# A change to a kernel

A Trainium2 kernel in raw Bass. Each change is traced through the code before it is run; then its result is given, and at the end why.

## The inputs

The reference program's inputs, by name, type and shape:

~~~text
L0_attn_u: float32 [2, 512, 256]
L0_attn_in_proj_kernel: float32 [256, 1288]
L0_attn_conv1d_weight: float32 [768, 4]
L0_attn_conv1d_bias: float32 [768]
L0_attn_dt_bias: float32 [8]
L0_attn_A_log: float32 [8]
L0_attn_D: float32 [8]
L0_attn_norm_weight: float32 [512]
L0_attn_out_proj_kernel: float32 [512, 256]
L0_ffn_in_gamma: float32 [256]
L0_ffn_in_beta: float32 [256]
L0_ffn_agg_w: float32 [256, 256]
L0_ffn_agg_b: float32 [256]
L0_ffn_pn_gamma: float32 [256]
L0_ffn_pn_beta: float32 [256]
L0_ffn_d1_w: float32 [256, 1024]
L0_ffn_d1_b: float32 [1024]
L0_ffn_d2_w: float32 [1024, 256]
L0_ffn_d2_b: float32 [256]
L0_ffn_bc_w: float32 [256, 256]
L0_ffn_bc_b: float32 [256]
L0_ffn_gate_w: float32 [256, 256]
L0_ffn_gate_b: float32 [256]
L0_ffn_out_gamma: float32 [256]
L0_ffn_out_beta: float32 [256]
~~~

## The kernel

This version passes the check below. Parts that the changes do not touch are left out, as marked.

~~~python
from contextlib import ExitStack
import concourse.bass as bass
from concourse import mybir
F32 = mybir.dt.float32
BF16 = mybir.dt.bfloat16
F32R = mybir.dt.float32r
AX = mybir.AxisListType
ALU = mybir.AluOpType
ACT = mybir.ActivationFunctionType
P = 128
def macaron_program(nc: bass.Bass, a, out):
    NB, L, D = a["u"].shape
    KT = D // P
    NT = NB * L // P
    NC = L // P
    DI, CW = a["out_proj"].shape[0], a["conv_w"].shape[1]
# ... lines 17 to 21 left out
    H = a["d1_w"].shape[1]
    HT = H // P
    STEPS = 4
    PAIRS = NT // 2
    LAST = [NC * (b + 1) - 1 for b in range(NB)]
    ORDER = LAST + [i for i in range(NT) if i not in LAST]
    EPS_LN, EPS_FFN = 1e-5, 1e-6
    with ExitStack() as ctx:
        def sb(name, shape, dt=F32):
            return ctx.enter_context(nc.sbuf_tensor(name, shape, dt))
# ... lines 32 to 37 left out
        bank = [x[:, :] for x in banks]
        x_sb = [sb(f"x{n}", [P, NT, D]) for n in range(3)]
# ... lines 40 to 47 left out
        yd = sb("yd", [P, 2, DI])
        ident = sb("ident", [P, P])
        ones = sb("ones", [P, P])
# ... lines 51 to 59 stand in the diff
        w_gate = sb("w_gate", [P, KT, D])
        w_agg = sb("w_agg", [P, KT, D])
        w_bc = sb("w_bc", [P, KT, D])
# ... lines 63 to 69 stand in the diff
        ROWS = [[("in_gamma", KT), ("in_beta", KT), ("agg_b", KT), ("pn_gamma", KT), ("pn_beta", KT)],
                [("d2_b", KT), ("d1_b", HT), ("norm_w", XT), ("conv_b", CT)]]
        row_at, n_rows = {}, [0, 0]
# ... lines 73 to 76 left out
        rows = [yd[0:n_rows[g], 0, g * P:(g + 1) * P] for g in range(2)]
        xl = yd[0:NB * KT, 0, 2 * P:3 * P]
        cols = [sb(f"cols{g}", [P, n_rows[g]]) for g in range(2)]
        def col(name):
            g, at, n = row_at[name]
            return cols[g][:, at:at + n]
# ... lines 83 to 111 left out
        xsq = sb("xsq", [P, KT, NB])
# ... lines 113 to 143 stand in the diff
        usq = flat_cv[:, 2 * DI:3 * DI]
        xc = sb("xc", [P, CT, NB * L])
# ... lines 146 to 152 stand in the diff
            return w[:, q % 2 * n:(q % 2 + 1) * n]
# ... lines 154 to 175 left out
        GT = sb("GT", [P, 2, P])
# ... lines 177 to 182 stand in the diff
        xdt = xw
        S_first = x_sb[0][:, :, :].rearrange("p t n -> p (t n)").rearrange("p (s n) -> p s n", n=DI)
# ... lines 185 to 188 left out
        ld_xl, ld_agg, ld_gate, ld_bc, ld_aff, ld_head, ld_in, ld_conv, ld_out = map(
            sem, "ld_xl ld_agg ld_gate ld_bc ld_aff ld_head ld_in ld_conv ld_out".split())
        ld_rows = [sem(f"ld_rows{g}") for g in range(2)]
        ld_x = [sem(f"ld_x{b}") for b in range(NB)]
        ld_d = [sem(n) for n in ("ld_d1_first", "ld_d1_second", "ld_d2_first", "ld_d2_second")]
        consts_zeroed, consts_done, gamma_ready, beta_ready, out_scaled = map(
            sem, "consts_zeroed consts_done gamma_ready beta_ready out_scaled".split())
        rows_T, cols_ready = map(sem, "rows_T cols_ready".split())
        bn_done, ag_done, ve_done, rstd_done, nb_done, nb_in_done, xn_first, xn_mamba, xn2_done, xnn_done = map(
            sem, "bn_done ag_done ve_done rstd_done nb_done nb_in_done xn_first xn_mamba xn2_done xnn_done".split())
        last_ve_done, last_rstd_done = map(sem, "last_ve_done last_rstd_done".split())
        xnT_ps, xnT_done, gate_ps, sg_done = map(sem, "xnT_ps xnT_done gate_ps sg_done".split())
        w_in_hi, w_in_lo, xnT_hi, xnT_lo = map(sem, "w_in_hi w_in_lo xnT_hi xnT_lo".split())
        xnT2_ps, xnT2_done, gate2_ps, sg2_done = map(sem, "xnT2_ps xnT2_done gate2_ps sg2_done".split())
# ... lines 203 to 221 stand in the diff
        xt_ps, xt_done, xdt_done, xw_done, xD_done, st_ps, Sd_done, S_done = map(
            sem, "xt_ps xt_done xdt_done xw_done xD_done st_ps Sd_done S_done".split())
        y_ps, yoff_ps, yo_done, yd_done, xo_done, u_done, ss_done, se_done, sr_done = map(
# ... lines 225 to 230 left out
        def as_row(v):
            return v.rearrange("(o n) -> o n", o=1)
        def every_partition(v):
            return as_row(v).to_broadcast([P, v.shape[0]])
        def all_of(n):
            return 16 * n
# ... lines 237 to 245 left out
        def offs(p):
            return sum(i % NC > 0 for i in ORDER[:p])
        THOUGHT_AT = NB + 1
# ... lines 249 to 258 stand in the diff
            for b in range(NB):
                sp.dma_start(x_sb[0][:, NC * b:NC * (b + 1), :], x_tiles[:, NC * b:NC * (b + 1), :]).then_inc(ld_x[b], 16)
            sp.dma_start(rows_gate_b, as_row(a["gate_b"]).to_broadcast([2, D])).then_inc(ld_gate, 16)
            sp.dma_start(gam[:, :], every_partition(a["out_gamma"])).then_inc(ld_aff, 16)
            sp.dma_start(bet[:, :], every_partition(a["out_beta"])).then_inc(ld_aff, 16)
            for n, name in enumerate(("dt_bias", "A_log", "D")):
# ... lines 265 to 272 stand in the diff
            for p, i in enumerate(ORDER):
                sp.wait_ge(x_done, NT + p + 1)
                sp.dma_start(out_tiles[:, i, :], x_sb[3][:, i, :]).then_inc(stored, 16)
# ... lines 276 to 284 stand in the diff
                               pattern=[[1, P]], channel_multiplier=-1).then_inc(consts_done, 1)
            pool.affine_select(out=after[:, :], in_=after[:, :], compare_op=ALU.is_gt, fill=0.0, base=0,
                               pattern=[[-1, P]], channel_multiplier=1).then_inc(consts_done, 1)
            def inv_root(dst, src, n):
                return pool.tensor_tensor(dst, src, mhalf[:, 0:1].to_broadcast([P, n]), ALU.pow)
            def ln_rstd(k):
                pool.wait_ge(ve_done, k + 1)
                n = slice(bn_before[k], bn_before[k + 1])
                inv_root(rstd[:, n], ve[:, n], len(LN_TILES[k])).then_inc(rstd_done, 1)
            def thought_rstd(n):
                pool.wait_ge(vs_done, n + 2)
                inv_root(rs[:, :], vs[:, :], NB).then_inc(rs_done, 1)
            def add_beta(x, part):
# ... lines 298 to 323 stand in the diff
                pool.tensor_tensor(o[:, pair, :], o[:, pair, :], xn[:, pair, :], ALU.add).then_inc(o_done, 1)
# ... lines 325 to 364 left out
                pool.tensor_scalar(w_out[:, t, :], w_out[:, t, :], col("norm_w")[:, t:t + 1], None, ALU.mult).then_inc(out_scaled, 1)
# ... lines 366 to 420 left out
            ln_rstd(OUT2 + 2)
# ... lines 422 to 434 stand in the diff
                dst, done = (xnT1, xnT_done) if r == 0 else (xnT[:, 0, :, :], xnT_hi)
                act.activation(dst[:, :, 2 * P * g:2 * P * (g + 1)], bank[n % 2].rearrange("p (t n) -> p t n", t=KT),
                               ACT.Copy).then_inc(done, 1)
            def gate(i):
                act.wait_ge(gate_ps, i + 1)
                act.activation(sg[:, i, :], bank[(2, 3, 6, 7)[i % 4]][:, 0:D], ACT.Tanh, scale=0.5).then_inc(sg_done, 1)
            def gelu(n):
                act.wait_ge(hb_done, NB * (n + 1))
                if n >= 1:
                    act.wait_ge(d2_ps, n)
                act.activation(Hh[:, :, 0, :], hb[:, :, :], ACT.Gelu).then_inc(gelu_done, 1)
# ... lines 446 to 452 left out
            def mid(q):
                act.wait_ge(w_left, 2 * (q + 1))
                act.activation(part(q, 1), w_rest[q], ACT.Copy).then_inc(w_mid, 1)
            def in_hi(t):
                act.wait_ge(ld_in, 16)
                act.activation(w_in[:, 0, t, :], raw_in[:, t, :], ACT.Copy).then_inc(w_in_hi, 1)
            def first_pair(g):
                at = bn_before[g]
                act.wait_ge(nb_in_done, g + 1)
# ... lines 462 to 495 stand in the diff
            for i in range(NC, NT):
                gate(i)
            def normalise_pair(g):
                at = bn_before[MAMBA[g]]
# ... lines 500 to 614 left out
        def _(pe):
# ... lines 616 to 636 left out
            def gate(i):
                if i == 0:
                    pe.wait_ge(ld_gate, all_of(2))
                if i >= 4:
                    pe.wait_ge(sg_done, i - 3)
                pe.wait_ge(xnT_done, i // 2 + 1)
                dst = bank[(2, 3, 6, 7)[i % 4]][:, 0:D]
                for t in range(KT):
                    pe.matmul(dst, xnT1[:, t, i * P:(i + 1) * P], w_gate[:, t, :], start=(t == 0), stop=False)
                if i == 0:
                    pe.wait_ge(ones_r_done, 1)
                    pe.wait_ge(gate_b_done, 2)
                pe.matmul(dst, ones_r[:, :], gate_b_parts[:, :], start=False, stop=True).then_inc(gate_ps, 1)
            def average(at, t, moving):
                return pe.matmul(bank[5][:, at:at + NB], avg[:, :], moving, start=(t == 0), stop=(t == KT - 1))
# ... lines 652 to 668 left out
            def thought_agg(f):
# ... lines 670 to 673 left out
                width = NB + 1 if f == 0 else NB
                for m in range(KT):
                    at = m * (NB + 1)
                    for t in range(KT):
                        last = pe.matmul(bank[4][:, at:at + width], w_agg[:, t, m * P:(m + 1) * P], xg[:, t, 0:width],
# ... lines 679 to 732 stand in the diff
                    for t in range(KT):
# ... lines 734 to 741 stand in the diff
                        for t in range(HT):
                            last = pe.matmul(bank[5][:, AT_DOWN + m * 3 * NB:AT_DOWN + (m + 1) * 3 * NB], w_d2[:, c, t, m * P:(m + 1) * P],
# ... lines 744 to 751 stand in the diff
                    for t in range(KT):
                        last = pe.matmul(bank[4][:, b * D:(b + 1) * D], th_rep[:, t, b, :], w_bc[:, t, :], start=False,
                                         stop=(b == NB - 1 and t == KT - 1))
                last.then_inc(bc_ps, 1)
# ... lines 756 to 777 stand in the diff
            turn(1, 0)
            turn(1, 1)
# ... lines 780 to 979 left out
        def _(dve):
# ... lines 981 to 995 left out
            def without_high(q, at, to):
                dve.wait_ge(w_hi, q + 1)
                if q < KT:
                    dve.scalar_tensor_tensor(out=w_rest[q][:, at:to], in0=raw[q][:, at:to], scalar=col("pn_gamma")[:, q:q + 1],
                                             in1=part(q, 0)[:, at:to], op0=ALU.mult, op1=ALU.subtract).then_inc(w_left, (to - at) // 512)
                else:
                    dve.tensor_tensor(w_rest[q][:, at:to], raw[q][:, at:to], part(q, 0)[:, at:to], ALU.subtract).then_inc(w_left, (to - at) // 512)
            def low(q, at, to):
                dve.wait_ge(w_mid, q + 1)
                dve.tensor_tensor(part(q, 2)[:, at:to], w_rest[q][:, at:to], part(q, 1)[:, at:to], ALU.subtract).then_inc(w_lo, (to - at) // 512)
# ... lines 1006 to 1009 left out
            over_t = lambda v: v.unsqueeze(1).to_broadcast([P, KT, NB])
            agg_out = bank[4][:, 0:KT * (NB + 1)].rearrange("p (t c) -> p t c", t=KT)
            def centring():
                dve.wait_ge(consts_done, 3)
# ... lines 1014 to 1019 stand in the diff
# ... lines 1020 to 1023 left out
                dve.tensor_tensor(xsq[:, :, :], xc_col[:, :, :], xc_col[:, :, :], ALU.mult).then_inc(xl_done, 1)
# ... lines 1025 to 1032 stand in the diff
                dve.tensor_copy(d2b[:, :, 0, :], wide(col("d2_b"))).then_inc(d2b_done, 1)
# ... lines 1034 to 1037 left out
            def first_thought():
                dve.wait_ge(agg_ps, 1)
                dve.tensor_tensor(c0[:, :], agg_out[:, :, NB], col("agg_b"), ALU.add).then_inc(c0_done, 1)
                dve.wait_ge(c0_done, 1)
                dve.wait_ge(rs_done, 1)
# ... lines 1043 to 1121 stand in the diff
                    dve.scalar_tensor_tensor(out=c1b[:, :, b], in0=gW[:, :], scalar=nmrs[:, b:b + 1], in1=c1[:, :], op0=ALU.mult,
# ... lines 1123 to 1131 stand in the diff
                                             op1=ALU.add).then_inc(hb_done, 1)
# ... lines 1133 to 1139 stand in the diff
                dve.wait_ge(d2_ps, n + 1)
                dve.tensor_reduce(T[:, :, 0, :], bank[5][:, AT_DOWN:AT_DOWN + KT * 3 * NB].rearrange("p (t c b) -> p t b c", t=KT, c=3),
# ... lines 1142 to 1149 stand in the diff
            def gated(i):
                b = i // NC
                dve.scalar_tensor_tensor(out=o[:, i, :], in0=sg[:, i, :], scalar=1.0, in1=bank[4][:, b * D:(b + 1) * D],
                                         op0=ALU.add, op1=ALU.mult).then_inc(ob_done, 1)
            def out_centred(k):
                for n, i in enumerate(LN_TILES[k]):
                    dve.scalar_tensor_tensor(out=o[:, i, :], in0=o[:, i, :], scalar=mv[:, bn_before[k] + n, 0:1], in1=gam[:, :],
                                             op0=ALU.subtract, op1=ALU.mult).then_inc(og_done, 1)
            def out_added(f, before, k):
# ... lines 1159 to 1165 stand in the diff
            tiles_of = lambda t: lambda n, i: t[:, i, :]
            x = x_sb[0]
            def first_bn(i):
                dve.wait_ge(ld_x[i // NC], 16)
                dve.bn_stats(bn[:, i, :], x[:, i, :]).then_inc(bn_done, 1)
            def first_ve(g):
                for i in PAIR[g]:
                    dve.wait_ge(bn_done, i + 1)
                    dve.bn_aggr(mv[:, i, :], bn[:, i, :]).then_inc(ag_done, 1)
                dve.wait_ge(ag_done, 2 * g + 2)
                dve.tensor_scalar(ve[:, 2 * g:2 * g + 2], mv[:, 2 * g:2 * g + 2, 1], EPS_LN, None, ALU.add).then_inc(ve_done, 1)
            def first_bias(g):
                dve.wait_ge(rstd_done, g + 1)
                dve.scalar_tensor_tensor(out=nb_in[:, 2 * g:2 * g + 2], in0=mv[:, 2 * g:2 * g + 2, 0], scalar=-1.0, in1=rstd[:, 2 * g:2 * g + 2],
                                         op0=ALU.mult, op1=ALU.mult).then_inc(nb_in_done, 1)
# ... lines 1181 to 1252 stand in the diff
                    dve.wait_ge(sg_done, i + 1)
# ... lines 1254 to 1259 left out
            def mamba_bias(g):
                at = bn_before[MAMBA[g]]
# ... lines 1262 to 1264 left out
            dve.wait_ge(gamma_ready, 1)
# ... lines 1266 to 1271 stand in the diff
            out_stats(1)
# ... lines 1273 to 1413 left out
            for p in range(NT):
# ... lines 1415 to 1421 stand in the diff
                    masked(p + 1)
# ... lines 1423 to 1456 left out
                    dve.tensor_tensor(xg[:, :, 0:NB], bank[5][:, AT_IN:AT_IN + KT * NB].rearrange("p (t b) -> p t b", t=KT), wide(col("in_gamma")),
                                      ALU.mult).then_inc(xg_done, 1)
# ... lines 1459 to 1513 left out
~~~

## The check

Each version is built for the chip and then run in the instruction-level simulator with its race detector on. The run must end, and the outputs must be finite and agree with the reference within bounds. A version can fail by a data race, a semaphore race, a deadlock, NaN or inf, wrong values, a read of memory that it has not written, or a refusal by the build. The simulator fills memory that was never written with NaN and refuses most reads of bytes that still belong to an earlier tile.

## Change 1, to the kernel above

~~~diff
--- before.py
+++ after.py
@@ -51,9 +51,8 @@
         avg = sb("avg", [P, P])
         tri = sb("tri", [P, P])
         after_r = sb("after_r", [P, P], F32R)
-        ones_r = sb("ones_r", [2, P], F32R)
+        ones_r = sb("ones_r", [P, P], F32R)
         mhalf = sb("mhalf", [P, 1])
-        half_row = sb("half_row", [1, P])
         NI = a["in_proj"].shape[1]
         w_in = sb("w_in", [P, 2, KT, NI], F32R)
         w_out = sb("w_out", [P, XT, D])
@@ -63,7 +62,7 @@
         w_d1 = sb("w_d1", [P, 3, KT, H], BF16)
         w_d2 = sb("w_d2", [P, 3, HT, D], BF16)
         conv_w = sb("conv_w", [P, CT, CW])
-        gate_b_parts = sb("gate_b_parts", [2, D], F32R)
+        gate_b_parts = sb("gate_b_parts", [P, D], F32R)
         gam = sb("gam", [P, D])
         bet = sb("bet", [P, D])
         head_par = sb("head_par", [P, 3, NH])
@@ -113,31 +112,28 @@
         xg = sb("xg", [P, KT, NB + 1])
         c0 = sb("c0", [P, KT])
         th = sb("th", [P, NB, KT, NB])
-        tg = sb("tg", [P, KT, NB + 2])
-        dc = sb("dc", [P, KT, NB])
-        dcb = sb("dcb", [P, KT, NB])
-        sq = sb("sq", [P, KT, NB])
-        T = sb("T", [P, KT, 4, NB])
+        T = sb("T", [P, KT, 7, NB])
         Hh = sb("Hh", [P, HT, 3, NB])
         d2b = sb("d2b", [P, KT, 3, NB])
         def high(t):
             return t.bitcast(BF16)[:, :, :, 1::2]
         T_high, H_high, d2b_high = high(T[:, :, :, :]), high(Hh[:, :, :, :]), high(d2b[:, :, :, :])
         ident_b = sb("ident_b", [P, P], BF16)
-        centre = sb("centre", [P, 2, P], BF16)
+        centre = sb("centre", [P, 3, P], BF16)
         mu = sb("mu", [P, 2, NB])
         m2 = sb("m2", [P, NB])
-        dmean = sb("dmean", [P, NB])
+        moments = sb("moments", [P, 2, NB])
         vs = sb("vs", [P, NB])
         rs = sb("rs", [P, NB])
         nmrs = sb("nmrs", [P, NB])
         gW = sb("gW", [P, HT])
         c1 = sb("c1", [P, HT])
+        c1_half = sb("c1_half", [P, HT])
         c1b = sb("c1b", [P, HT, NB])
         hs = sb("hs", [P, HT, NB])
         hb = sb("hb", [P, HT, NB])
         warm = sb("warm", [P, 1])
-        row_bc_b = sb("row_bc_b", [1, NB, D])
+        bc_b_parts = sb("bc_b_parts", [P, D], F32R)
         cv = sb("cv", [P, 3, L])
         flat_cv = cv[:, :, :].rearrange("p t n -> p (t n)")
         uT = flat_cv[:, 0:2 * DI].rearrange("p (s t n) -> p s t n", s=2, n=P)
@@ -146,7 +142,7 @@
         flat_xc = xc[:, :, :].rearrange("p t n -> p (t n)")
         raw = [flat_xc[:, q * KT * H // 2:(q + 1) * KT * H // 2] for q in range(4)]
         xnT1 = flat_xc[:, 2 * KT * H:2 * KT * H + KT * NT * P].rearrange("p (t n) -> p t n", t=KT)
-        AT_IN, AT_MEAN, AT_VAR, AT_DOWN = 0, 8, 12, 32
+        AT_IN, AT_MEAN, AT_VAR, AT_DOWN, HW = 0, 8, 24, 32, 8
         def part(q, c):
             w = (w_d1, w_d2)[q // 2][:, c, :, :].rearrange("p t n -> p (t n)")
             n = KT * H // 2
@@ -177,6 +173,8 @@
         Bt = sb("Bt", [P, 2, P])
         after = GT[:, 0, :]
         rows_gate_b = Bt[0:2, :, :].rearrange("o a p -> o (a p)")
+        rows_bc_b = yd[0:2, 1, 0:D]
+        bc_b_low = yd[0:2, 1, D:2 * D]
         xt = sb("xt", [P, NT, DI])
         w_rest = [xt[:, 2 * q:2 * q + 2, :].rearrange("p t n -> p (t n)") for q in range(4)]
         xw = sb("xw", [P, 2, DI])
@@ -203,19 +201,19 @@
         w_hi, w_left, w_mid, w_lo = map(sem, "w_hi w_left w_mid w_lo".split())
         centre_done, d2b_done, warm_done = map(sem, "centre_done d2b_done warm_done".split())
         xl_ps, xl_done, beta_in_done, xg_done = map(sem, "xl_ps xl_done beta_in_done xg_done".split())
-        last_ps, last_done, agg_ps, c0_done, th0_done, tg_done, mean0_ps, mu_done, dc_done, dcb_done, sq0_done, var0_ps = map(
-            sem, "last_ps last_done agg_ps c0_done th0_done tg_done mean0_ps mu_done dc_done dcb_done sq0_done var0_ps".split())
-        th_done, sq_done, t_left, t_lo, mean_ps, m2_done, vs_done, rs_done, nmrs_done, c1b_done = map(
-            sem, "th_done sq_done t_left t_lo mean_ps m2_done vs_done rs_done nmrs_done c1b_done".split())
-        gW_done, c1_done, h_ps, hs_done, hb_done, gelu_done, h_left, h_lo = map(
-            sem, "gW_done c1_done h_ps hs_done hb_done gelu_done h_left h_lo".split())
-        d2_ps, rep_done, bc_ps = map(sem, "d2_ps rep_done bc_ps".split())
-        ob_done, o_done, og_done, xb_done, x_done = map(sem, "ob_done o_done og_done xb_done x_done".split())
+        last_ps, agg_ps, c0_done, th0_done, mean0_ps, mu_done = map(
+            sem, "last_ps agg_ps c0_done th0_done mean0_ps mu_done".split())
+        th_done, sq_done, sq_left, sq_lo, t_left, t_lo, mean_ps, moments_done, m2_done, vs_done, rs_done, nmrs_done, c1b_done = map(
+            sem, "th_done sq_done sq_left sq_lo t_left t_lo mean_ps moments_done m2_done vs_done rs_done nmrs_done c1b_done".split())
+        c1_ps, gW_done, c1_done, h_ps, hs_done, hb_done, gelu_done, h_left, h_lo = map(
+            sem, "c1_ps gW_done c1_done h_ps hs_done hb_done gelu_done h_left h_lo".split())
+        d2_ps, rep_done, bc_ps, bc_b_done = map(sem, "d2_ps rep_done bc_ps bc_b_done".split())
+        ob_done, o_done, og_done, xb_first, xb_done, x_done = map(sem, "ob_done o_done og_done xb_first xb_done x_done".split())
         dt_ps, dt_v, dt_n, dt_e, dt_l, dt_done, ea_done, dA_done, cs_ps, cs_done, rest_done, exps_done, wd_done = map(
             sem, "dt_ps dt_v dt_n dt_e dt_l dt_done ea_done dA_done cs_ps cs_done rest_done exps_done wd_done".split())
         proj_ps, tap0_done, conv_done, xc_done, z_ps, sz_done = map(
             sem, "proj_ps tap0_done conv_done xc_done z_ps sz_done".split())
-        ones_r_done, gate_b_done = map(sem, "ones_r_done gate_b_done".split())
+        ones_r_done, gate_b_done, rows_zeroed = map(sem, "ones_r_done gate_b_done rows_zeroed".split())
         after_done, dA_hi, dA_lo, R_lo_first, R_lo_done = map(sem, "after_done dA_hi dA_lo R_lo_first R_lo_done".split())
         R_done, seg_ready, E_done, M_done, G_ps, GT_done, Bt_ps, Bt_done = map(
             sem, "R_done seg_ready E_done M_done G_ps GT_done Bt_ps Bt_done".split())
@@ -249,10 +247,15 @@
         STEP_AT = {THOUGHT_AT + 1 + s: s for s in range(STEPS)}
         @block.sync
         def _(sp):
+            def load_rows(g, names):
+                for name in names:
+                    _, at, n = row_at[name]
+                    sp.dma_start(rows[g][at:at + n, :], a[name].rearrange("(t p) -> t p", p=P)).then_inc(ld_rows[g], 16)
             for b in range(NB):
                 sp.dma_start(xl[b * KT:(b + 1) * KT, :], a["u"][b, L - 1, :].rearrange("(t p) -> t p", p=P)).then_inc(ld_xl, 16)
-            for t in range(KT):
-                sp.dma_start(raw[t], a["d1_w"][t * P:(t + 1) * P, :]).then_inc(ld_d[t], 16)
+            load_rows(0, ("in_gamma", "in_beta", "agg_b"))
+            sp.dma_start(w_agg[:, :, :], a["agg_w"].rearrange("(t p) n -> p t n", p=P)).then_inc(ld_agg, 16)
+            load_rows(1, ("d2_b", "d1_b", "norm_w", "conv_b"))
             for h in range(2):
                 rows_of = a["d2_w"][h * H // 2:(h + 1) * H // 2, :]
                 sp.dma_start(raw[2 + h].rearrange("p (t n) -> p t n", n=D), rows_of.rearrange("(t p) n -> p t n", p=P)).then_inc(ld_d[2 + h], 16)
@@ -265,8 +268,7 @@
                 sp.dma_start(head_par[:, n, :], every_partition(a[name])).then_inc(ld_head, 16)
             sp.dma_start(conv_w[:, :, :], a["conv_w"].rearrange("(t p) k -> p t k", p=P)).then_inc(ld_conv, 16)
             sp.dma_start(w_gate[:, :, :], a["gate_w"].rearrange("(t p) n -> p t n", p=P)).then_inc(ld_gate, 16)
-            for b in range(NB):
-                sp.dma_start(row_bc_b[:, b, :], as_row(a["bc_b"])).then_inc(ld_bc, 16)
+            sp.dma_start(rows_bc_b, as_row(a["bc_b"]).to_broadcast([2, D])).then_inc(ld_bc, 16)
             sp.dma_start(w_bc[:, :, :], a["bc_w"].rearrange("(t p) n -> p t n", p=P)).then_inc(ld_bc, 16)
             sp.dma_start(raw_in, a["in_proj"].rearrange("(t p) n -> p t n", p=P)).then_inc(ld_in, 16)
             sp.dma_start(w_out[:, :, :], a["out_proj"].rearrange("(t p) n -> p t n", p=P)).then_inc(ld_out, 16)
@@ -276,9 +278,12 @@
             sp.wait_ge(stored, all_of(NT))
         @block.gpsimd
         def _(pool):
-            for t, v in ((ident, 0.0), (ones, 1.0), (avg, 1.0 / D), (tri, 1.0), (after, 1.0), (mhalf, -0.5), (half_row, 0.5)):
+            for t, v in ((ident, 0.0), (ones, 1.0), (avg, 1.0 / D), (tri, 1.0), (after, 1.0), (mhalf, -0.5)):
                 pool.memset(t[:, :], v).then_inc(consts_zeroed, 1)
-            pool.wait_ge(consts_zeroed, 7)
+            pool.memset(gate_b_parts[:, :].bitcast(F32), 0.0).then_inc(rows_zeroed, 1)
+            pool.memset(bc_b_parts[:, :].bitcast(F32), 0.0).then_inc(rows_zeroed, 1)
+            pool.memset(T[:, :, 3, :], 1.0).then_inc(rows_zeroed, 1)
+            pool.wait_ge(consts_zeroed, 6)
             pool.affine_select(out=ident[:, :], in_=ident[:, :], compare_op=ALU.not_equal, fill=1.0, base=0,
                                pattern=[[-1, P]], channel_multiplier=1).then_inc(consts_done, 1)
             pool.affine_select(out=tri[:, :], in_=tri[:, :], compare_op=ALU.is_ge, fill=0.0, base=0,
@@ -298,26 +303,18 @@
                 pool.wait_ge(beta_ready, 1)
                 pool.tensor_tensor(x[:, part, :], x[:, part, :],
                                    bet[:, :].unsqueeze(1).to_broadcast([P, part.stop - part.start, D]), ALU.add).then_inc(xb_done, 1)
-            def pair_beta(g):
-                pool.wait_ge(xn_first, 2 * g + 2)
-                add_beta(x_sb[0], slice(2 * g, 2 * g + 2))
             pool.wait_ge(consts_done, 3)
+            pool.wait_ge(vs_done, 1)
             pool.wait_ge(vs_done, 1)
             inv_root(rs[:, :], vs[:, :], NB).then_inc(rs_done, 1)
             thought_rstd(0)
             thought_rstd(1)
+            ln_rstd(0)
             thought_rstd(2)
-            ln_rstd(0)
-            pool.wait_ge(h_lo, 2)
-            pair_beta(0)
+            ln_rstd(1)
             thought_rstd(3)
-            ln_rstd(1)
             ln_rstd(2)
-            pool.wait_ge(h_lo, 3)
-            pair_beta(1)
             ln_rstd(3)
-            pair_beta(2)
-            pair_beta(3)
             def add_xn(g):
                 pair = slice(2 * g, 2 * g + 2)
                 pool.wait_ge(ob_done, 2 * g + 2)
@@ -422,13 +419,11 @@
             ln_rstd(OUT2 + 3)
         @block.scalar
         def _(act):
-            def load_rows(g):
-                for name, n in ROWS[g]:
-                    at = row_at[name][1]
-                    act.dma_start(rows[g][at:at + n, :], a[name].rearrange("(t p) -> t p", p=P)).then_inc(ld_rows[g], 16)
-            load_rows(0)
-            act.dma_start(w_agg[:, :, :], a["agg_w"].rearrange("(t p) n -> p t n", p=P)).then_inc(ld_agg, 16)
-            load_rows(1)
+            for name in ("pn_gamma", "pn_beta"):
+                _, at, n = row_at[name]
+                act.dma_start(rows[0][at:at + n, :], a[name].rearrange("(t p) -> t p", p=P)).then_inc(ld_rows[0], 16)
+            for t in range(KT):
+                act.dma_start(raw[t], a["d1_w"][t * P:(t + 1) * P, :]).then_inc(ld_d[t], 16)
             def turn(r, g):
                 n = PAIRS * r + g
                 act.wait_ge(xnT_ps, n + 1)
@@ -462,34 +457,34 @@
                 for n, i in enumerate(PAIR[g]):
                     act.activation(xn[:, i, :], x_sb[0][:, i, :], ACT.Identity, bias=nb_in[:, i:i + 1], scale=rstd[:, at + n:at + n + 1])\
                        .then_inc(xn_first, 1)
-            act.wait_ge(consts_zeroed, 7)
+            act.wait_ge(consts_zeroed, 6)
             act.activation(warm[:, :], mhalf[:, :], ACT.Gelu).then_inc(warm_done, 1)
+            act.wait_ge(consts_done, 3)
+            act.activation(after_r[:, :], after[:, :], ACT.Copy).then_inc(after_done, 1)
+            act.activation(ones_r[:, :], ones[:, :], ACT.Copy).then_inc(ones_r_done, 1)
             hi(0)
             hi(1)
             hi(2)
             mid(0)
+            mid(1)
             hi(3)
-            mid(1)
-            gelu(0)
             mid(2)
             mid(3)
+            gelu(0)
+            in_hi(0)
             gelu(1)
-            in_hi(0)
+            first_pair(0)
             in_hi(1)
             gelu(2)
-            act.wait_ge(consts_done, 3)
-            act.activation(after_r[:, :], after[:, :], ACT.Copy).then_inc(after_done, 1)
-            act.activation(ones_r[:, :], ones[0:2, :], ACT.Copy).then_inc(ones_r_done, 1)
-            first_pair(0)
-            gelu(3)
             turn(0, 0)
             first_pair(1)
+            gelu(3)
             gate(0)
-            turn(0, 1)
             first_pair(2)
             gate(1)
+            turn(0, 1)
+            first_pair(3)
             gate(2)
-            first_pair(3)
             gate(3)
             turn(0, 2)
             turn(0, 3)
@@ -679,54 +674,38 @@
                                          start=(t == 0), stop=(t == KT - 1))
                 last.then_inc(agg_ps, 1)
             def first_mean(f):
-                pe.wait_ge(th0_done, NB if f == 0 else NB + 1)
+                pe.wait_ge(th0_done, NB + f)
                 for t in range(KT):
                     last = average(AT_MEAN, t, th[:, f, t, :])
                 last.then_inc(mean0_ps, 1)
-            def up_whole():
-                pe.wait_ge(tg_done, 2)
-                for q in range(KT):
-                    pe.wait_ge(ld_d[q], 16)
+            def bias_of_hidden(t):
+                pe.wait_ge(ld_d[t], 16)
+                pe.wait_ge(cols_ready, 1)
                 for m in range(HT):
-                    if m == HT // 2:
-                        pe.wait_ge(sq0_done, 1)
-                        for t in range(KT):
-                            last = average(AT_VAR, t, sq[:, t, :])
-                        last.then_inc(var0_ps, 1)
-                    at = m * (NB + 2)
-                    for t in range(KT):
-                        last = pe.matmul(bank[4][:, at:at + NB + 2], raw[t][:, m * P:(m + 1) * P], tg[:, t, :],
-                                         start=(t == 0), stop=(t == KT - 1))
-                last.then_inc(h_ps, 1)
-            def down_whole():
-                pe.wait_ge(gelu_done, 1)
-                for q in (2, 3):
-                    pe.wait_ge(ld_d[q], 16)
-                half = HT // 2
-                for m in range(KT):
-                    for t in range(HT):
-                        at = t % half * D + m * P
-                        last = pe.matmul(bank[5][:, AT_DOWN + m * NB:AT_DOWN + (m + 1) * NB], raw[2 + t // half][:, at:at + P], Hh[:, t, 0, :],
-                                         start=(t == 0), stop=(t == HT - 1))
-                last.then_inc(d2_ps, 1)
+                    last = pe.matmul(bank[6][:, t * HT + m:t * HT + m + 1], raw[t][:, m * P:(m + 1) * P], col("pn_beta")[:, t:t + 1],
+                                     start=True, stop=True)
+                last.then_inc(c1_ps, 1)
             def up(f, s):
                 n = STEPS * f + s
-                pe.wait_ge(sq_done, n)
+                pe.wait_ge(sq_lo, n + 1)
+                if n == 0:
+                    pe.wait_ge(centre_done, 4)
+                    pe.wait_ge(rows_zeroed, 3)
                 for t in range(KT):
-                    last = pe.matmul(bank[5][:, AT_MEAN:AT_MEAN + 2 * NB], avg[:, :], T[:, t, 0::3, :], start=(t == 0), stop=(t == KT - 1))
+                    last = pe.matmul(bank[5][:, AT_MEAN:AT_MEAN + 7 * NB], centre[:, 2, :], T_high[:, t, :, :], start=(t == 0), stop=(t == KT - 1))
                 last.then_inc(mean_ps, 1)
-                pe.wait_ge(t_lo, n)
-                if n == 1:
+                if n == 0:
                     pe.wait_ge(w_lo, 2 * KT)
-                    pe.wait_ge(centre_done, 3)
                     pe.wait_ge(d2b_done, 3)
+                    pe.wait_ge(c0_done, 1)
+                width = 4 if n == 0 else 3
                 for m in range(HT):
                     for c in range(3):
                         for t in range(KT):
-                            last = pe.matmul(bank[4][:, m * 3 * NB:(m + 1) * 3 * NB], w_d1[:, c, t, m * P:(m + 1) * P], T_high[:, t, 0:3, :],
+                            last = pe.matmul(bank[4][:, m * HW:m * HW + width * NB], w_d1[:, c, t, m * P:(m + 1) * P], T_high[:, t, 0:width, :],
                                              start=(c == 0 and t == 0), stop=(c == 2 and t == KT - 1))
                 last.then_inc(h_ps, 1)
-                pe.wait_ge(vs_done, n + 2)
+                pe.wait_ge(moments_done, n + 1)
                 both = bank[5][:, AT_DOWN:AT_DOWN + KT * 3 * NB]
                 pe.matmul(both, ident_b[:, :], d2b_high[:, :, :, :], start=True, stop=False)
                 for m in range(KT):
@@ -734,8 +713,8 @@
                         pe.matmul(both[:, m * 3 * NB:(m + 1) * 3 * NB], centre[:, 0 if t == m else 1, :], T_high[:, t, 0:3, :], start=False, stop=False)
             def down(f, s):
                 n = STEPS * f + s
-                pe.wait_ge(h_lo, n)
-                if n == 1:
+                pe.wait_ge(h_lo, n + 1)
+                if n == 0:
                     pe.wait_ge(w_lo, 8)
                 for m in range(KT):
                     for c in range(3):
@@ -744,8 +723,9 @@
                                              H_high[:, t, :, :], start=False, stop=(m == KT - 1 and c == 2 and t == HT - 1))
                 last.then_inc(d2_ps, 1)
             def spread_bias(f):
-                pe.wait_ge(ld_bc, all_of(NB + 1))
-                pe.matmul(bank[4], half_row[:, :], row_bc_b[:, :, :].rearrange("o b n -> o (b n)"), start=True, stop=False)
+                pe.wait_ge(ld_bc, all_of(2))
+                pe.wait_ge(bc_b_done, 3)
+                pe.matmul(bank[4], ones_r[:, :], bc_b_parts[:, :].unsqueeze(1).to_broadcast([P, NB, D]), start=True, stop=False)
             def spread(f):
                 pe.wait_ge(rep_done, NB * (f + 1))
                 for b in range(NB):
@@ -756,22 +736,23 @@
             last_in()
             thought_agg(0)
             turn_rows(1)
+            bias_of_hidden(0)
             first_mean(0)
-            up_whole()
-            down_whole()
-            for s in range(1, STEPS):
+            bias_of_hidden(1)
+            for s in range(STEPS):
                 up(0, s)
+                if s == 2:
+                    turn(0, 0)
                 if s == 3:
-                    turn(0, 0)
+                    gate(0)
                 down(0, s)
-            gate(0)
             spread_bias(0)
             spread(0)
+            gate(1)
             turn(0, 1)
-            gate(1)
             gate(2)
+            gate(3)
             turn(0, 2)
-            gate(3)
             turn(0, 3)
             for i in range(NC, NT):
                 gate(i)
@@ -1014,6 +995,7 @@
                 dve.tensor_copy(ident_b[:, :], ident[:, :]).then_inc(centre_done, 1)
                 dve.tensor_tensor(centre[:, 0, :], ident[:, :], avg[:, :], ALU.subtract).then_inc(centre_done, 1)
                 dve.tensor_scalar(centre[:, 1, :], avg[:, :], -1.0, None, ALU.mult).then_inc(centre_done, 1)
+                dve.tensor_copy(centre[:, 2, :], avg[:, :]).then_inc(centre_done, 1)
             def last_columns():
                 dve.wait_ge(xl_ps, 1)
                 dve.tensor_copy(xcol[:, :, :], bank[5][:, AT_IN:AT_IN + NB * KT].rearrange("p (b t) -> p t b", b=NB)).then_inc(xl_done, 1)
@@ -1025,8 +1007,6 @@
                 columns(0)
                 dve.tensor_tensor(xg[:, :, 0:NB], xc_col[:, :, :], wide(col("in_gamma")), ALU.mult).then_inc(xg_done, 1)
                 dve.tensor_copy(xg[:, :, NB:NB + 1], col("in_beta").unsqueeze(2)).then_inc(beta_in_done, 1)
-                at = row_at["pn_gamma"][1]
-                dve.tensor_copy(tg[:, :, NB:NB + 2], cols[0][:, at:at + 2 * KT].rearrange("p (c t) -> p t c", c=2)).then_inc(tg_done, 1)
                 dve.wait_ge(xl_ps, 3)
                 dve.tensor_scalar(vs[:, :], bank[5][:, AT_VAR:AT_VAR + NB], 1.0 + EPS_FFN, EPS_LN * EPS_FFN, ALU.mult, ALU.add).then_inc(vs_done, 1)
             def d2_bias():
@@ -1043,79 +1023,53 @@
                 for b in range(NB):
                     dve.scalar_tensor_tensor(out=th[:, 0, :, b], in0=agg_out[:, :, b], scalar=rs[:, b:b + 1], in1=c0[:, :], op0=ALU.mult,
                                              op1=ALU.add).then_inc(th0_done, 1)
-                dve.wait_ge(th0_done, NB)
-                dve.tensor_tensor(tg[:, :, 0:NB], th[:, 0, :, :], wide(col("pn_gamma")), ALU.mult).then_inc(tg_done, 1)
-            def first_moments():
-                dve.wait_ge(mean0_ps, 1)
-                mean = bank[5][:, AT_MEAN:AT_MEAN + NB]
-                dve.tensor_tensor(dc[:, :, :], th[:, 0, :, :], over_t(mean), ALU.subtract).then_inc(dc_done, 1)
-                dve.tensor_copy(mu[:, 0, :], mean).then_inc(mu_done, 1)
-                dve.wait_ge(dc_done, 1)
-                dve.tensor_tensor(sq[:, :, :], dc[:, :, :], dc[:, :, :], ALU.mult).then_inc(sq0_done, 1)
-                dve.tensor_tensor(dcb[:, :, :], dc[:, :, :], wide(col("d2_b")), ALU.add).then_inc(dcb_done, 1)
-            def first_variance():
-                dve.wait_ge(var0_ps, 1)
-                dve.tensor_scalar(vs[:, :], bank[5][:, AT_VAR:AT_VAR + NB], EPS_FFN, None, ALU.add).then_inc(vs_done, 1)
-            def first_hidden():
-                dve.wait_ge(mu_done, 1)
-                dve.wait_ge(rs_done, 2)
-                dve.scalar_tensor_tensor(out=nmrs[:, :], in0=mu[:, 0, :], scalar=-1.0, in1=rs[:, :], op0=ALU.mult, op1=ALU.mult).then_inc(nmrs_done, 1)
-                dve.wait_ge(h_ps, 1)
-                hidden = bank[4][:, 0:HT * (NB + 2)].rearrange("p (m j) -> p m j", m=HT)
-                dve.tensor_tensor(c1[:, :], hidden[:, :, NB + 1], col("d1_b"), ALU.add).then_inc(c1_done, 1)
-                dve.tensor_copy(gW[:, :], hidden[:, :, NB]).then_inc(gW_done, 1)
+            def hidden_bias():
+                dve.wait_ge(c1_ps, 2)
+                dve.tensor_tensor(c1_half[:, :], bank[6][:, 0:HT], col("d1_b"), ALU.add).then_inc(c1_done, 1)
                 dve.wait_ge(c1_done, 1)
-                dve.wait_ge(nmrs_done, 1)
-                for b in range(NB):
-                    dve.scalar_tensor_tensor(out=c1b[:, :, b], in0=hidden[:, :, NB], scalar=nmrs[:, b:b + 1], in1=c1[:, :], op0=ALU.mult,
-                                             op1=ALU.add).then_inc(c1b_done, 1)
-                for b in range(NB):
-                    dve.wait_ge(c1b_done, b + 1)
-                    dve.scalar_tensor_tensor(out=hb[:, :, b], in0=hidden[:, :, b], scalar=rs[:, b:b + 1], in1=c1b[:, :, b], op0=ALU.mult,
-                                             op1=ALU.add).then_inc(hb_done, 1)
-            def first_end():
-                dve.wait_ge(d2_ps, 1)
-                dve.wait_ge(dcb_done, 1)
-                dve.tensor_tensor(T[:, :, 0, :], bank[5][:, AT_DOWN:AT_DOWN + KT * NB].rearrange("p (t b) -> p t b", t=KT), dcb[:, :, :],
-                                  ALU.add).then_inc(th_done, 1)
+                dve.tensor_tensor(c1[:, :], bank[6][:, HT:2 * HT], c1_half[:, :], ALU.add).then_inc(c1_done, 1)
             def second_thought():
                 dve.wait_ge(agg_ps, 2)
                 dve.tensor_tensor(th[:, 1, :, :], agg_out[:, :, 0:NB], wide(c0[:, :]), ALU.add).then_inc(th0_done, 1)
-            def second_centred():
-                dve.wait_ge(mean0_ps, 2)
+            def thought_centred(f):
+                dve.wait_ge(mean0_ps, f + 1)
                 mean = bank[5][:, AT_MEAN:AT_MEAN + NB]
-                dve.tensor_tensor(T[:, :, 0, :], th[:, 1, :, :], over_t(mean), ALU.subtract).then_inc(th_done, 1)
+                dve.tensor_tensor(T[:, :, 0, :], th[:, f, :, :], over_t(mean), ALU.subtract).then_inc(th_done, 1)
                 dve.tensor_copy(mu[:, 0, :], mean).then_inc(mu_done, 1)
             def thoughts(f, s):
-                return s if f == 0 else STEPS + 1 + s
-            def means(f, s):
-                return s if f == 0 else STEPS + 1 + s
+                return (STEPS + 1) * f + s + 1
             def step_parts(f, s):
                 n = STEPS * f + s
                 now = T[:, :, 0, :]
                 dve.wait_ge(th_done, thoughts(f, s))
-                dve.tensor_tensor(T[:, :, 3, :], now, now, ALU.mult).then_inc(sq_done, 1)
                 dve.tensor_tensor(T[:, :, 1, :], now, T_high[:, :, 0, :], ALU.subtract).then_inc(t_left, 1)
-                dve.wait_ge(t_left, n)
+                dve.tensor_tensor(T[:, :, 4, :], now, now, ALU.mult).then_inc(sq_done, 1)
+                dve.wait_ge(t_left, n + 1)
                 dve.tensor_tensor(T[:, :, 2, :], T[:, :, 1, :], T_high[:, :, 1, :], ALU.subtract).then_inc(t_lo, 1)
+                dve.wait_ge(sq_done, n + 1)
+                dve.tensor_tensor(T[:, :, 5, :], T[:, :, 4, :], T_high[:, :, 4, :], ALU.subtract).then_inc(sq_left, 1)
+                dve.wait_ge(sq_left, n + 1)
+                dve.tensor_tensor(T[:, :, 6, :], T[:, :, 5, :], T_high[:, :, 5, :], ALU.subtract).then_inc(sq_lo, 1)
             def step_mean(f, s):
                 n = STEPS * f + s
-                mean, squares = bank[5][:, AT_MEAN:AT_MEAN + NB], bank[5][:, AT_MEAN + NB:AT_MEAN + 2 * NB]
-                dve.wait_ge(mean_ps, n)
-                dve.tensor_copy(dmean[:, :], mean).then_inc(m2_done, 1)
-                k = means(f, s)
-                dve.wait_ge(mu_done, k)
-                new = (s if f == 0 else s + 1) % 2
-                dve.tensor_tensor(mu[:, new, :], mean, mu[:, 1 - new, :], ALU.add).then_inc(mu_done, 1)
-                dve.wait_ge(m2_done, 2 * n - 1)
-                dve.tensor_tensor(m2[:, :], mean, dmean[:, :], ALU.mult).then_inc(m2_done, 1)
-                dve.wait_ge(m2_done, 2 * n)
-                dve.scalar_tensor_tensor(out=vs[:, :], in0=squares, scalar=EPS_FFN, in1=m2[:, :], op0=ALU.add,
+                sums = bank[5][:, AT_MEAN:AT_MEAN + 2 * HW].rearrange("p (k r) -> p k r", k=2)[:, :, 0:3 * NB]
+                dve.wait_ge(mean_ps, n + 1)
+                dve.tensor_reduce(moments[:, :, :], sums.rearrange("p k (c b) -> p k b c", c=3), AX.X, ALU.add).then_inc(moments_done, 1)
+                dve.wait_ge(moments_done, n + 1)
+                dve.tensor_tensor(m2[:, :], moments[:, 0, :], moments[:, 0, :], ALU.mult).then_inc(m2_done, 1)
+                dve.wait_ge(mu_done, thoughts(f, s))
+                dve.tensor_tensor(mu[:, (s + 1) % 2, :], moments[:, 0, :], mu[:, s % 2, :], ALU.add).then_inc(mu_done, 1)
+                dve.wait_ge(m2_done, n + 1)
+                dve.scalar_tensor_tensor(out=vs[:, :], in0=moments[:, 1, :], scalar=EPS_FFN, in1=m2[:, :], op0=ALU.add,
                                          op1=ALU.subtract).then_inc(vs_done, 1)
             def step_scale(n):
                 dve.wait_ge(rs_done, n + 2)
-                dve.scalar_tensor_tensor(out=nmrs[:, :], in0=dmean[:, :], scalar=-1.0, in1=rs[:, :], op0=ALU.mult,
+                dve.scalar_tensor_tensor(out=nmrs[:, :], in0=moments[:, 0, :], scalar=-1.0, in1=rs[:, :], op0=ALU.mult,
                                          op1=ALU.mult).then_inc(nmrs_done, 1)
+                if n == 0:
+                    dve.wait_ge(h_ps, 1)
+                    dve.tensor_copy(gW[:, :], bank[4][:, 0:HT * HW].rearrange("p (m r) -> p m r", m=HT)[:, :, 3 * NB]).then_inc(gW_done, 1)
+                    dve.wait_ge(c1_done, 2)
                 dve.wait_ge(nmrs_done, n + 1)
                 dve.wait_ge(gW_done, 1)
                 for b in range(NB):
@@ -1123,9 +1077,9 @@
                                              op1=ALU.add).then_inc(c1b_done, 1)
             def step_hidden(n):
                 dve.wait_ge(h_ps, n + 1)
-                dve.tensor_reduce(hs[:, :, :], bank[4][:, 0:HT * 3 * NB].rearrange("p (m c j) -> p m j c", m=HT, c=3), AX.X, ALU.add)\
-                   .then_inc(hs_done, 1)
-                dve.wait_ge(hs_done, n)
+                hidden = bank[4][:, 0:HT * HW].rearrange("p (m r) -> p m r", m=HT)[:, :, 0:3 * NB]
+                dve.tensor_reduce(hs[:, :, :], hidden.rearrange("p m (c j) -> p m j c", c=3), AX.X, ALU.add).then_inc(hs_done, 1)
+                dve.wait_ge(hs_done, n + 1)
                 for b in range(NB):
                     dve.wait_ge(c1b_done, NB * n + b + 1)
                     dve.scalar_tensor_tensor(out=hb[:, :, b], in0=hs[:, :, b], scalar=rs[:, b:b + 1], in1=c1b[:, :, b], op0=ALU.mult,
@@ -1133,7 +1087,7 @@
             def step_gelu(n):
                 dve.wait_ge(gelu_done, n + 1)
                 dve.tensor_tensor(Hh[:, :, 1, :], Hh[:, :, 0, :], H_high[:, :, 0, :], ALU.subtract).then_inc(h_left, 1)
-                dve.wait_ge(h_left, n)
+                dve.wait_ge(h_left, n + 1)
                 dve.tensor_tensor(Hh[:, :, 2, :], Hh[:, :, 1, :], H_high[:, :, 1, :], ALU.subtract).then_inc(h_lo, 1)
             def step_end(f, s):
                 n = STEPS * f + s
@@ -1142,8 +1096,8 @@
                                   AX.X, ALU.add).then_inc(th_done, 1)
             def repeat_thought(f):
                 dve.wait_ge(th_done, thoughts(f, STEPS))
-                dve.wait_ge(mu_done, means(f, STEPS))
-                mean = mu[:, (STEPS - 1 if f == 0 else STEPS) % 2, :]
+                dve.wait_ge(mu_done, thoughts(f, STEPS))
+                mean = mu[:, STEPS % 2, :]
                 for b in range(NB):
                     dve.tensor_scalar(th_rep[:, :, b, :], T[:, :, 0, b].unsqueeze(2).to_broadcast([P, KT, P]), mean[:, b:b + 1], 0.5,
                                       ALU.add, ALU.mult).then_inc(rep_done, 1)
@@ -1159,7 +1113,7 @@
                 dve.wait_ge(rstd_done, k + 1)
                 for n, i in enumerate(LN_TILES[k]):
                     dve.wait_ge(og_done, NT * f + before + n + 1)
-                    dve.wait_ge(xb_done, before // 2 + 1 if f == 0 else PAIRS + before + n + 1)
+                    dve.wait_ge(*((xb_first, i + 1) if f == 0 else (xb_done, before + n + 1)))
                     at = bn_before[k] + n
                     dve.scalar_tensor_tensor(out=x_sb[2 * f + 1][:, i, :], in0=o[:, i, :], scalar=rstd[:, at:at + 1],
                                              in1=x_sb[2 * f][:, i, :], op0=ALU.mult, op1=ALU.add).then_inc(x_done, 1)
@@ -1181,72 +1135,92 @@
             def low_in(t):
                 dve.wait_ge(w_in_hi, t + 1)
                 dve.tensor_tensor(w_in[:, 1, t, :], raw_in[:, t, :], w_in[:, 0, t, :].bitcast(F32), ALU.subtract).then_inc(w_in_lo, 1)
+            def tile_beta(i):
+                dve.wait_ge(beta_ready, 1)
+                dve.wait_ge(xn_first, i + 1)
+                dve.tensor_tensor(x[:, i, :], x[:, i, :], bet[:, :], ALU.add).then_inc(xb_first, 1)
+            def gate_bias():
+                dve.wait_ge(ld_gate, all_of(2))
+                dve.wait_ge(consts_done, 3)
+                dve.wait_ge(rows_zeroed, 1)
+                dve.tensor_scalar(gate_b_parts[0:2, :], rows_gate_b, -1.0, None, ALU.mult).then_inc(gate_b_done, 1)
+                dve.wait_ge(gate_b_done, 1)
+                dve.scalar_tensor_tensor(out=gate_b_parts[0:2, :], in0=gate_b_parts[0:2, :].bitcast(F32), scalar=after[0:2, 0:1],
+                                         in1=rows_gate_b, op0=ALU.mult, op1=ALU.add).then_inc(gate_b_done, 1)
+            def broadcast_bias():
+                dve.wait_ge(ld_bc, all_of(2))
+                dve.wait_ge(rows_zeroed, 2)
+                dve.tensor_scalar(bc_b_low, rows_bc_b, 0.5, None, ALU.mult).then_inc(bc_b_done, 1)
+                dve.tensor_scalar(bc_b_parts[0:2, :], rows_bc_b, -0.5, None, ALU.mult).then_inc(bc_b_done, 1)
+                dve.wait_ge(bc_b_done, 2)
+                dve.scalar_tensor_tensor(out=bc_b_parts[0:2, :], in0=bc_b_parts[0:2, :].bitcast(F32), scalar=after[0:2, 0:1],
+                                         in1=bc_b_low, op0=ALU.mult, op1=ALU.add).then_inc(bc_b_done, 1)
             centring()
             last_columns()
             columns(1)
             d2_bias()
-            without_high(0, 0, 512)
             first_thought()
-            without_high(0, 512, 1024)
-            first_moments()
+            without_high(0, 0, 1024)
             without_high(1, 0, 1024)
-            first_variance()
-            low(0, 0, 512)
-            first_hidden()
-            low(0, 512, 1024)
+            low(0, 0, 1024)
             low(1, 0, 1024)
+            thought_centred(0)
+            step_parts(0, 0)
             without_high(2, 0, 1024)
-            first_end()
+            step_mean(0, 0)
+            without_high(3, 0, 1024)
+            hidden_bias()
+            low(2, 0, 512)
+            step_scale(0)
+            step_hidden(0)
+            low(2, 512, 1024)
+            low(3, 0, 512)
+            step_gelu(0)
+            low(3, 512, 1024)
+            first_bn(0)
+            first_bn(1)
+            step_end(0, 0)
             step_parts(0, 1)
-            without_high(3, 0, 512)
             step_mean(0, 1)
-            without_high(3, 512, 1024)
+            first_ve(0)
             step_scale(1)
             step_hidden(1)
-            low(2, 0, 512)
+            first_bias(0)
+            first_bn(2)
             step_gelu(1)
-            low(2, 512, 1024)
-            low(3, 0, 1024)
-            first_bn(0)
-            first_bn(1)
-            first_ve(0)
+            first_bn(3)
+            first_ve(1)
+            gate_bias()
             step_end(0, 1)
             step_parts(0, 2)
             step_mean(0, 2)
-            first_bn(2)
+            first_bn(4)
             step_scale(2)
             step_hidden(2)
-            first_bn(3)
+            first_bias(1)
+            first_bn(5)
             step_gelu(2)
-            first_bias(0)
-            first_ve(1)
-            first_bn(4)
-            dve.wait_ge(ld_gate, all_of(2))
-            dve.wait_ge(consts_done, 3)
-            dve.tensor_scalar(gate_b_parts[:, :], rows_gate_b, -1.0, None, ALU.mult).then_inc(gate_b_done, 1)
-            dve.wait_ge(gate_b_done, 1)
-            dve.scalar_tensor_tensor(out=gate_b_parts[:, :], in0=gate_b_parts[:, :].bitcast(F32), scalar=after[0:2, 0:1],
-                                     in1=rows_gate_b, op0=ALU.mult, op1=ALU.add).then_inc(gate_b_done, 1)
-            dve.wait_ge(ld_aff, all_of(2))
-            dve.tensor_scalar(bet[:, :], bet[:, :], 0.5, None, ALU.mult).then_inc(beta_ready, 1)
+            broadcast_bias()
+            first_ve(2)
             step_end(0, 2)
             step_parts(0, 3)
             step_mean(0, 3)
-            first_bn(5)
+            first_bn(6)
             step_scale(3)
             step_hidden(3)
-            first_ve(2)
+            first_bias(2)
+            first_bn(7)
             step_gelu(3)
-            first_bias(1)
-            first_bias(2)
-            first_bn(6)
-            first_bn(7)
+            first_ve(3)
+            dve.wait_ge(ld_aff, all_of(2))
+            dve.tensor_scalar(bet[:, :], bet[:, :], 0.5, None, ALU.mult).then_inc(beta_ready, 1)
+            dve.tensor_scalar(gam[:, :], gam[:, :], 0.5, None, ALU.mult).then_inc(gamma_ready, 1)
             step_end(0, 3)
             repeat_thought(0)
-            first_ve(3)
             first_bias(3)
-            dve.tensor_scalar(gam[:, :], gam[:, :], 0.5, None, ALU.mult).then_inc(gamma_ready, 1)
             low_in(0)
+            for i in range(NC):
+                tile_beta(i)
             dve.wait_ge(bc_ps, 1)
             def gated_pair(g):
                 for i in PAIR[g]:
@@ -1266,6 +1240,8 @@
             gated_pair(0)
             gated_pair(1)
             low_in(1)
+            for i in range(NC, NT):
+                tile_beta(i)
             out_stats(0)
             gated_pair(2)
             out_centred(OUT1[0])
@@ -1415,7 +1391,7 @@
                 i, j = ORDER[p], p % 2
                 step = STEP_AT.get(p)
                 if step == 0:
-                    second_centred()
+                    thought_centred(1)
                 if step is not None:
                     step_parts(1, step)
                 if p + 1 < NT:
~~~

### Trace

1. Diff inventory.
- Buffers: `ones_r` and `gate_b_parts` grow to P partitions. `half_row`, `tg`, `dc`, `dcb`, `sq`, `dmean` and `row_bc_b` go. `T` gets 7 slots, `centre` gets 3. `moments`, `c1_half` and `bc_b_parts` are new. `AT_VAR` moves 12 to 24, and `HW = 8`.
- Views: `rows_bc_b` and `bc_b_low` lie in `yd` slot 1.
- Semaphores: new `sq_left`, `sq_lo`, `moments_done`, `c1_ps`, `bc_b_done`, `xb_first`, `rows_zeroed`; several go.
- Sync and ACT: row and d1 loads move between queues; `ld_bc` gets two DMAs.
- Pool: six counted constant memsets, three `rows_zeroed` memsets, reordered `ln_rstd`, a doubled `vs_done` wait, `pair_beta` gone.
- ACT: reordered.
- PE: `up_whole` and `down_whole` go, `bias_of_hidden` writes bank 6, `up`/`down` start at n = 0, the bias spread uses F32R, and `turn(0, 0)` and `gate(0)` move inside steps.
- DVE: first step made uniform, `hidden_bias`, `tile_beta`, `gate_bias`, `broadcast_bias`, new interleaving.

2. Shapes. `bank[4][:, b * D:...]` filling 512 columns and slices of 1024 in `raw` fit NB = 2, D = 256, KT = 2, H = 1024, HT = 8, NT = 8, NC = 4. Bank 5: averages cover 8..21 (7*NB = 14), the variance 24..25, down 32..43. The reduce view is 8:24 as two groups of 8, taking 8..13 (slots 0,1,2) and 16..21 (slots 4,5,6). Columns 14 and 15 hold slot 3 and are skipped. Bank 4: m*8 plus width 4*2 = 8 fills each block exactly, and gW is column 6. All intervals are disjoint.

3. Is T fully written before the first read? Slot 3 comes from Pool `memset(T[:, :, 3, :], 1.0)`, and `up` at n = 0 waits `rows_zeroed` 3. The high half of 1.0 is bf16 1.0. Slots 0,1,2,4,5,6 come from `thought_centred(0)` and `step_parts(0, 0)`. PE waits only `sq_lo` 1, which is the last DVE instruction of the group. The Trainium skill (PSUM page) gives VectorE a strict FIFO queue, and the Vector page says the next op starts only after the previous pipe flush. So t_lo, and the `mu` copy that reads bank 5, precede it. Same-engine reads within the group have their own waits: `t_left` n+1, `sq_done` n+1, `sq_left` n+1.

4. Counts of `th_done` and `mu_done`. f = 0: centred gives 1, the four steps give 5. `thoughts(0, s)` = s+1; `thoughts(0, 4)` = 5. f = 1: centred gives 6, `thoughts(1, 0)` = 6, last 10. `mu` slots: s writes (s+1)%2 from s%2, starting at 0, and the end reads 4%2 = 0. These agree.

5. `vs_done`/`rs_done`: the first pair is 1/1; step n gives vs n+2 and rs n+2; `step_scale(n)` waits n+2. The doubled wait on `vs_done` 1 is idle. Moments: the reduce gives n+1, m2 gives n+1, both waited as n+1. PE resumes writing bank 5 on `moments_done` n+1, and that reduce is now the only PSUM read of `step_mean`. No bank 5 overlap follows.

6. Hidden arithmetic. Bank 6 gets column t*8+m, t = 0 and 1 in separate columns; each `start=True` clears bits, not data. `hidden_bias` waits `c1_ps` 2, adds one PSUM operand at a time, with `c1_done` 1 between; `step_scale(0)` waits 2. Does an earlier bank 6 user exist? `turn_rows` is in left-out lines and its bank is not shown. Among the printed uses, gate(2) takes bank 6 next, after PE waits `h_lo` 4, which follows `hidden_bias` on DVE.

7. Weight splits. `without_high` of 1024 increments `w_left` by 2, matching `mid(q)` at 2(q+1). `low(0)` and `low(1)` give `w_lo` 4, the value `up(0, 0)` needs. `low(2)` and `low(3)` in halves bring 8. ACT mid(3) needs `w_left` 8 from `without_high(3)`, issued before `hidden_bias`. gelu(0) follows mid(3), so `step_gelu(0)` and then `low(3, 512, 1024)` proceed, and down(0,0) gets both waits.

8. Is there a cycle in the new interleaving? `first_bias(0)` comes after `step_hidden(1)`; ACT `first_pair(0)` after gelu(1), needing `nb_in_done` 1. PE `turn(0, 0)` after up(0,2) needs that pair, present before gelu(2). gelu(2) needs `hb_done` 6 and `d2_ps` 2, both earlier. ACT `turn(0, 0)` then feeds PE `gate(0)` after up(0,3). `gate_bias` was issued before `step_end(0, 1)`. ACT `first_pair(1)` needs `nb_in_done` 2, issued after `step_hidden(2)`. gelu(3) needs `h_ps` 4 through DVE and `d2_ps` 3, both ahead of `gate(0)`. `first_pair(2)` needs 3, after `step_hidden(3)`. Gate(1) on PE follows the spread, which needs `rep_done`, hence down(0,3), hence gelu(3), which is before ACT gate(0). No cycle.

9. Pool order: thought 0, 1, ln 0, thought 2, ln 1, thought 3, ln 2, ln 3. ve 1 is issued after `step_mean(0, 1)`, ve 2 before `step_end(0, 1)`, ve 3 before `step_end(0, 2)`, ve 4 after `step_gelu(3)`. Each precedes the DVE wait that needs the next Pool result; `first_bias(3)` gets `rstd_done` 4.

10. Beta on DVE. `tile_beta(0..3)` waits `xn_first` up to 4, from `first_pair(1)`, before the `bc_ps` wait. `tile_beta(4..7)` needs 8 from ACT `first_pair(3)`, which follows ACT `turn(0, 1)`; its PE partner waits only `first_pair(1)`. `out_added` at f = 0 waits `xb_first` i+1, all issued by then. At f = 1 the count drops PAIRS, equal to the four removed pair increments.

11. Padded bias rows. Pool zeroes all 128 rows; DVE waits `rows_zeroed` 1 and 2 before overwriting 0:2. `after[0,0]` = 0 and `after[1,0]` = 1, so row 0 is the rounded value and row 1 the remainder; for bc both are halved. PE waits `bc_b_done` 3 and `gate_b_done` 2. `ones_r` is copied whole from `ones` after `consts_done` 3. `rows_bc_b` (yd slot 1, 0..255) is clear of the rows and `xl` in slot 0, and `bc_b_low` is 256..511. `ld_bc` 32 matches two DMAs.

12. Is the memset through `.bitcast(F32)` legal for a buffer an F32R matmul reads? The Trainium skill does not say whether the builder demands a rounding writer. Zero is exact either way, so values are safe; a refusal stays conceivable.

13. `ld_rows[0]` now gets increments from two queues. Its wait is left out; a wait on the full 80 would be indifferent to order. `consts_zeroed` 6 matches six memsets at the printed waits. SBUF shrinks: `row_bc_b` 2048 bytes and `half_row` 512 go, against 1024 for `bc_b_parts`, 256 for `centre` and little else.

14. Weighing. Every printed count, first write and cross-engine edge closes. The riskiest new access is PE reading all seven slots of `T_high` in `up(0, 0)`, closed by `pe.wait_ge(sq_lo, n + 1)` with `pe.wait_ge(rows_zeroed, 3)`. Residual doubt lies in the F32R memset and the unseen bank of `turn_rows`. The forecast is a pass.

Verdict before the run: it passes the check (chance of passing: 72 in 100).

### Result

The version passed the check. It also gave the right result on a Trainium2 chip.

## Why change 1 passed

A near version failed with a semaphore race:

~~~text
SemaphoreRace: DVE (I-2570) waits for semaphore $102 ld_gate >= 16, which can be met by SP (I-66) (incremented it to 16) and also by SP (I-73) (incremented it to 32): on hardware the wait may pass after either.
~~~

From that version to this one:

~~~diff
--- before.py
+++ after.py
@@ -1141,5 +1141,5 @@
                 dve.tensor_tensor(x[:, i, :], x[:, i, :], bet[:, :], ALU.add).then_inc(xb_first, 1)
             def gate_bias():
-                dve.wait_ge(ld_gate, 16)
+                dve.wait_ge(ld_gate, all_of(2))
                 dve.wait_ge(consts_done, 3)
                 dve.wait_ge(rows_zeroed, 1)
@@ -1149,5 +1149,5 @@
                                          in1=rows_gate_b, op0=ALU.mult, op1=ALU.add).then_inc(gate_b_done, 1)
             def broadcast_bias():
-                dve.wait_ge(ld_bc, 16)
+                dve.wait_ge(ld_bc, all_of(2))
                 dve.wait_ge(rows_zeroed, 2)
                 dve.tensor_scalar(bc_b_low, rows_bc_b, 0.5, None, ALU.mult).then_inc(bc_b_done, 1)
~~~

The easiest place to break is the wait ahead of the two bias splits. `ld_gate` collects two DMAs, each adding 16: the one that fills `rows_gate_b` and the later one that fills `w_gate`. `gate_bias` reads only `rows_gate_b`, so waiting for the first DMA alone looks sufficient. The near version did that with `dve.wait_ge(ld_gate, 16)`. Its message says the wait can be met by SP (I-66) and also by SP (I-73). These are likely the bias-row DMA and the `w_gate` DMA, though the message does not name their buffers.

The deciding rule is in the message and on the Trainium skill's DMA page. DMAs issued from one engine need not complete in FIFO order. When two in flight share one semaphore, early engine completions of the later one can fill the earlier one's count. Here the later one is ordered neither after the wait nor after the earlier one's increments, so of the waits on `ld_gate` only one for both shows that the rows have landed.

Here `dve.wait_ge(ld_gate, all_of(2))` waits for 32, which needs both DMAs. The kernel before the change had the same wait.

`ld_bc` now has two DMAs, `rows_bc_b` and `w_bc`, and `dve.wait_ge(ld_bc, all_of(2))` covers both. The 16 in `broadcast_bias` has the same fault by the same rule, but the message names only `ld_gate`; a version with that line alone is not run.

The trace in hindsight. The forecast was right. Step 11 comes closest, with "`ld_bc` 32 matches two DMAs"; it never states why 16 would fail. DVE's `ld_gate` wait was never tested, though step 14 says "Every printed count" closes.

Step 3 is false in "the next op starts only after the previous pipe flush": the Vector page adds that a next op that is not held starts earlier. Step 1 is false in saying that `turn(0, 0)` moves inside the steps: it already stood in the step loop at `s == 3` and moves to `s == 2`; only `gate(0)` moves in.

These recounted numbers stand: T's columns 8 to 21, `w_left` 8, `w_lo` 8 and the 80 for `ld_rows[0]`. The PE side of `turn` in steps 8 and 10, and the banks of `turn_rows` in step 6, rested on left-out lines. The pass settles the doubt of step 12 about building the F32R memset, and the checker's view of `turn_rows`.

To carry over. When a change adds a consumer that needs only the first of several DMAs counted on one semaphore, check that its wait asks for the total of all DMAs on it that are ordered neither after the wait nor after the ones it counts, here `all_of(2)`. Where such DMAs are left out, a partial count does not say which transfer landed.
